# Ring re-cut from pairs of batches to single batches, with the final store split across the two hardware DMA queues

A Trainium2 kernel in raw Bass, reviewed for correctness before it was run.

## The reference

~~~python
import numpy as np
import jax
import jax.numpy as jnp
def _softmax(x, axis=-1):
    return jax.nn.softmax(x, axis=axis)
def _gelu(x):
    return jax.nn.gelu(x, approximate=True)
def _silu(x):
    return jax.nn.silu(x)
def _sigmoid(x):
    return jax.nn.sigmoid(x)
def _layernorm(x, axis=-1, eps=1e-05):
    m = jnp.mean(x, axis=axis, keepdims=True)
    v = jnp.var(x, axis=axis, keepdims=True)
    return (x - m) / jnp.sqrt(v + eps)
def _scatter_add(tgt, idx, src, axis=0):
    return tgt.at[idx].add(src)
def _segment_sum(src, seg, n):
    return jax.ops.segment_sum(src, seg, n)
kernel_name = 'mk_cond_resid_d1_seqx_r2_2180f5'
def setup_inputs(seed: int=0):
    np.random.seed(seed)
    _w = jnp.asarray
    def _rec_inputs():
        import jax
        import jax.numpy as jnp
        _rk = jax.random.key(seed)
        x = -7.109e-05 + 0.9999 * jax.random.normal(jax.random.fold_in(_rk, 1), (64, 128, 2048), jnp.float32)
        _lenS = 128 - jax.random.randint(jax.random.fold_in(_rk, 7), (64,), 0, max(1, 128 // 4) + 1, jnp.int32)
        _lenS2 = 128 - jax.random.randint(jax.random.fold_in(_rk, 8), (64,), 0, max(1, 128 // 4) + 1, jnp.int32)
        itok_B_0_15 = jax.random.randint(jax.random.fold_in(_rk, 11), (64,), 0, 16, jnp.int32)
        return (x, itok_B_0_15)
    x, itok_B_0_15 = _rec_inputs()
    def _L0_cond_setup():
        import jax, jax.numpy as jnp
        import numpy as np
        B, C, T = (64, 128, 2048)
        S, D = (16, 128)
        key = jax.random.key(seed)
        k1, k2, k3 = jax.random.split(key, 3)
        x = jax.random.normal(k1, (B, C, T), dtype=jnp.float32)
        condition = jax.random.randint(k2, (B,), 0, S, dtype=jnp.int64)
        bound = float(np.sqrt(6.0 / C))
        weights = jax.random.uniform(k3, (S, C, D), dtype=jnp.float32, minval=-bound, maxval=bound)
        return {'x': x, 'condition': condition, 'weights': weights}
    _L0_cond_all = _L0_cond_setup()
    _L0_cond_in = {k: v for k, v in _L0_cond_all.items() if k in ('weights',)}
    del _L0_cond_all
    return {'x': x, 'itok_B_0_15': itok_B_0_15, 'L0_cond_weights': _L0_cond_in['weights']}
def reference(x, itok_B_0_15, L0_cond_weights):
    import jax
    import jax.numpy as jnp
    def _L0_cond_ref(x, condition, weights):
        import jax, jax.numpy as jnp
        import numpy as np
        B, C, T = (64, 128, 2048)
        S, D = (16, 128)
        W = weights[condition]
        return jnp.einsum('bct,bcd->bdt', x, W)
    x = x + _L0_cond_ref(x, itok_B_0_15, L0_cond_weights)
    return x
_drawn_inputs = setup_inputs
def setup_inputs(seed=0):
    import zlib
    import numpy as np
    out = dict(_drawn_inputs(seed))
    spreads = {}
    factors = {}
    for name, (base, spread) in spreads.items():
        noise = np.random.default_rng([zlib.crc32(name.encode()), seed]).standard_normal(out[name].shape)
        drawn = base * np.exp(spread * noise) if base else spread * noise
        out[name] = jnp.asarray(drawn.astype(out[name].dtype))
    for name, factor in factors.items():
        out[name] = (out[name] * factor).astype(out[name].dtype)
    return out
~~~

## The kernel before

This version passed the check below.

~~~python
from contextlib import ExitStack
import concourse.bass as bass
from concourse import mybir
from concourse.alu_op_type import AluOpType
BANK_COLUMNS = 512
PSUM_BANKS = 8
STEPS = 8
PAIR = 2
RING_TURNS = 2
def conditioned_residual(nc, x, condition, weights, out):
    fp32 = mybir.dt.float32
    batches, channels, time = x.shape
    states, _, features = weights.shape
    turns = batches // STEPS
    matmuls = time // BANK_COLUMNS
    psum_slots = PSUM_BANKS // matmuls
    with ExitStack() as ctx:
        def sbuf(name, shape, dtype=fp32):
            return ctx.enter_context(nc.sbuf_tensor(name, shape, dtype))
        def sem(name):
            return ctx.enter_context(nc.semaphore(name))
        x_ring = sbuf("x_ring", [channels, RING_TURNS * STEPS * time])
        weight_table = sbuf("weight_table", [channels, states * features])
        chosen_weights = [sbuf(f"chosen_weights{u}", [channels, features]) for u in range(STEPS)]
        condition_row = sbuf("condition_row", [1, batches], condition.dtype)
        product = ctx.enter_context(nc.psum_tensor("product", [features, psum_slots, time], fp32))
        condition_loaded = sem("condition_loaded")
        table_loaded = sem("table_loaded")
        x_loaded = [sem(f"x_loaded{t}") for t in range(STEPS // PAIR)]
        out_stored = [sem(f"out_stored{t}") for t in range(STEPS // PAIR)]
        weights_chosen = sem("weights_chosen")
        product_done = sem("product_done")
        sum_done = sem("sum_done")
        def ring_column(turn, u):
            return (turn % RING_TURNS) * (STEPS * time) + u * time
        block = ctx.enter_context(nc.Block())
        @block.sync
        def _(sp):
            def load(turn, u):
                sp.dma_start(x_ring[:, bass.ds(ring_column(turn, u), PAIR * time)].rearrange("c (b t) -> c b t", b=PAIR),
                             x[bass.ds(turn * STEPS + u, PAIR)].rearrange("b c t -> c b t")
                             ).then_inc(x_loaded[u // PAIR], 16)
            for u in range(0, STEPS, PAIR):
                load(0, u)
            with sp.Fori(1, RING_TURNS) as turn:
                for u in range(0, STEPS, PAIR):
                    sp.wait_ge(x_loaded[u // PAIR], 16 * turn)
                    load(turn, u)
            with sp.Fori(RING_TURNS, turns) as turn:
                for u in range(0, STEPS, PAIR):
                    sp.wait_ge(x_loaded[u // PAIR], 16 * turn)
                    sp.wait_ge(out_stored[u // PAIR], 16 * (turn - RING_TURNS + 1))
                    load(turn, u)
        @block.gpsimd
        def _(pool):
            def choose(turn, u):
                state = pool.value_load(condition_row[0:1, bass.ds(turn * STEPS + u, 1)],
                                        min_val=0, max_val=states - 1)
                pool.tensor_copy(chosen_weights[u][:, :],
                                 weight_table[:, bass.ds(state * features, features)]
                                 ).then_inc(weights_chosen, 1)
            pool.wait_ge(condition_loaded, 16)
            pool.wait_ge(table_loaded, 16)
            for u in range(STEPS):
                choose(0, u)
            with pool.Fori(1, turns) as turn:
                for u in range(STEPS):
                    pool.wait_ge(product_done, (turn - 1) * STEPS + u + 1)
                    choose(turn, u)
        @block.tensor
        def _(pe):
            def multiply(turn, u):
                pe.wait_ge(x_loaded[u // PAIR], 16 * (turn + 1))
                pe.wait_ge(weights_chosen, turn * STEPS + u + 1)
                for m in range(matmuls):
                    last = pe.matmul(product[:, u % psum_slots, m * BANK_COLUMNS:(m + 1) * BANK_COLUMNS],
                                     chosen_weights[u][:, :],
                                     x_ring[:, bass.ds(ring_column(turn, u) + m * BANK_COLUMNS, BANK_COLUMNS)],
                                     start=True, stop=True)
                last.then_inc(product_done, 1)
            for u in range(STEPS):
                if u >= psum_slots:
                    pe.wait_ge(sum_done, u - psum_slots + 1)
                multiply(0, u)
            with pe.Fori(1, turns) as turn:
                for u in range(STEPS):
                    pe.wait_ge(sum_done, turn * STEPS + u - psum_slots + 1)
                    multiply(turn, u)
        @block.vector
        def _(dve):
            with dve.Fori(0, turns) as turn:
                for u in range(STEPS):
                    tile = x_ring[:, bass.ds(ring_column(turn, u), time)]
                    dve.wait_ge(product_done, turn * STEPS + u + 1)
                    dve.tensor_tensor(tile, product[:, u % psum_slots, :], tile,
                                      AluOpType.add).then_inc(sum_done, 1)
        @block.scalar
        def _(act):
            def store(turn, u):
                act.wait_ge(sum_done, turn * STEPS + u + PAIR)
                act.dma_start(out[bass.ds(turn * STEPS + u, PAIR)].rearrange("b c t -> c b t"),
                              x_ring[:, bass.ds(ring_column(turn, u), PAIR * time)].rearrange("c (b t) -> c b t", b=PAIR)
                              ).then_inc(out_stored[u // PAIR], 16)
            act.dma_start(condition_row[0:1, :], condition.rearrange("(o b) -> o b", o=1)
                          ).then_inc(condition_loaded, 16)
            act.dma_start(weight_table[:, :].rearrange("c (s d) -> c s d", s=states),
                          weights.rearrange("s c d -> c s d")).then_inc(table_loaded, 16)
            for u in range(0, STEPS, PAIR):
                store(0, u)
            with act.Fori(1, turns) as turn:
                for u in range(0, STEPS, PAIR):
                    act.wait_ge(out_stored[u // PAIR], 16 * turn)
                    store(turn, u)
            for u in range(0, STEPS, PAIR):
                act.wait_ge(out_stored[u // PAIR], 16 * turns)
def kernel(x, itok_B_0_15, L0_cond_weights):
    import numpy as np
    import concourse.bacc as bacc
    from concourse.bass_utils import run_bass_kernel_spmd
    nc = bacc.Bacc("TRN2", target_bir_lowering=False, num_devices=1)
    arrays = {
        "x": np.ascontiguousarray(x),
        "condition": np.ascontiguousarray(itok_B_0_15),
        "weights": np.ascontiguousarray(L0_cond_weights),
    }
    args = [nc.dram_tensor(name, a.shape, mybir.dt.from_np(a.dtype), kind="ExternalInput").ap()
            for name, a in arrays.items()]
    out = nc.dram_tensor("out", arrays["x"].shape, mybir.dt.float32, kind="ExternalOutput").ap()
    conditioned_residual(nc, *args, out)
    result = run_bass_kernel_spmd(nc, [arrays], core_ids=[0])
    return result.results[0]["out"]
~~~

## The change

The kernel adds to each batch of x its product with a weight matrix chosen by that batch's condition. This version moves one 1 MiB batch per DMA instead of two, keeping the 16-batch SBUF ring as four turns of four steps, so that stores can start sooner and slots free up earlier. To shorten the tail, the last batch's store is split in half: ScalarE issues the first half and SyncE, idle by then, issues the second.

~~~diff
--- before.py
+++ after.py
@@ -3,11 +3,10 @@
 from concourse import mybir
 from concourse.alu_op_type import AluOpType
 BANK_COLUMNS = 512
 PSUM_BANKS = 8
-STEPS = 8
-PAIR = 2
-RING_TURNS = 2
+STEPS = 4
+RING_TURNS = 4
 def conditioned_residual(nc, x, condition, weights, out):
     fp32 = mybir.dt.float32
     batches, channels, time = x.shape
     states, _, features = weights.shape
@@ -25,10 +24,11 @@
         condition_row = sbuf("condition_row", [1, batches], condition.dtype)
         product = ctx.enter_context(nc.psum_tensor("product", [features, psum_slots, time], fp32))
         condition_loaded = sem("condition_loaded")
         table_loaded = sem("table_loaded")
-        x_loaded = [sem(f"x_loaded{t}") for t in range(STEPS // PAIR)]
-        out_stored = [sem(f"out_stored{t}") for t in range(STEPS // PAIR)]
+        x_loaded = [sem(f"x_loaded{u}") for u in range(STEPS)]
+        out_stored = [sem(f"out_stored{u}") for u in range(STEPS)]
+        last_half = sem("last_half")
         weights_chosen = sem("weights_chosen")
         product_done = sem("product_done")
         sum_done = sem("sum_done")
         def ring_column(turn, u):
@@ -36,22 +36,28 @@
         block = ctx.enter_context(nc.Block())
         @block.sync
         def _(sp):
             def load(turn, u):
-                sp.dma_start(x_ring[:, bass.ds(ring_column(turn, u), PAIR * time)].rearrange("c (b t) -> c b t", b=PAIR),
-                             x[bass.ds(turn * STEPS + u, PAIR)].rearrange("b c t -> c b t")
-                             ).then_inc(x_loaded[u // PAIR], 16)
-            for u in range(0, STEPS, PAIR):
+                sp.dma_start(x_ring[:, bass.ds(ring_column(turn, u), time)],
+                             x[bass.ds(turn * STEPS + u, 1)].rearrange("b c t -> c (b t)")
+                             ).then_inc(x_loaded[u], 16)
+            for u in range(STEPS):
                 load(0, u)
             with sp.Fori(1, RING_TURNS) as turn:
-                for u in range(0, STEPS, PAIR):
-                    sp.wait_ge(x_loaded[u // PAIR], 16 * turn)
+                for u in range(STEPS):
+                    sp.wait_ge(x_loaded[u], 16 * turn)
                     load(turn, u)
             with sp.Fori(RING_TURNS, turns) as turn:
-                for u in range(0, STEPS, PAIR):
-                    sp.wait_ge(x_loaded[u // PAIR], 16 * turn)
-                    sp.wait_ge(out_stored[u // PAIR], 16 * (turn - RING_TURNS + 1))
+                for u in range(STEPS):
+                    sp.wait_ge(x_loaded[u], 16 * turn)
+                    sp.wait_ge(out_stored[u], 16 * (turn - RING_TURNS + 1))
                     load(turn, u)
+            last = turns - 1
+            sp.wait_ge(out_stored[STEPS - 1], 16 * last)
+            sp.wait_ge(sum_done, batches)
+            sp.dma_start(out[batches - 1, :, time // 2:time],
+                         x_ring[:, ring_column(last, STEPS - 1) + time // 2:ring_column(last, STEPS - 1) + time]
+                         ).then_inc(out_stored[STEPS - 1], 16)
         @block.gpsimd
         def _(pool):
             def choose(turn, u):
                 state = pool.value_load(condition_row[0:1, bass.ds(turn * STEPS + u, 1)],
@@ -69,9 +75,9 @@
                     choose(turn, u)
         @block.tensor
         def _(pe):
             def multiply(turn, u):
-                pe.wait_ge(x_loaded[u // PAIR], 16 * (turn + 1))
+                pe.wait_ge(x_loaded[u], 16 * (turn + 1))
                 pe.wait_ge(weights_chosen, turn * STEPS + u + 1)
                 for m in range(matmuls):
                     last = pe.matmul(product[:, u % psum_slots, m * BANK_COLUMNS:(m + 1) * BANK_COLUMNS],
                                      chosen_weights[u][:, :],
@@ -96,24 +102,33 @@
                                       AluOpType.add).then_inc(sum_done, 1)
         @block.scalar
         def _(act):
             def store(turn, u):
-                act.wait_ge(sum_done, turn * STEPS + u + PAIR)
-                act.dma_start(out[bass.ds(turn * STEPS + u, PAIR)].rearrange("b c t -> c b t"),
-                              x_ring[:, bass.ds(ring_column(turn, u), PAIR * time)].rearrange("c (b t) -> c b t", b=PAIR)
-                              ).then_inc(out_stored[u // PAIR], 16)
+                act.wait_ge(sum_done, turn * STEPS + u + 1)
+                act.dma_start(out[bass.ds(turn * STEPS + u, 1)].rearrange("b c t -> c (b t)"),
+                              x_ring[:, bass.ds(ring_column(turn, u), time)]
+                              ).then_inc(out_stored[u], 16)
             act.dma_start(condition_row[0:1, :], condition.rearrange("(o b) -> o b", o=1)
                           ).then_inc(condition_loaded, 16)
             act.dma_start(weight_table[:, :].rearrange("c (s d) -> c s d", s=states),
                           weights.rearrange("s c d -> c s d")).then_inc(table_loaded, 16)
-            for u in range(0, STEPS, PAIR):
+            for u in range(STEPS):
                 store(0, u)
-            with act.Fori(1, turns) as turn:
-                for u in range(0, STEPS, PAIR):
-                    act.wait_ge(out_stored[u // PAIR], 16 * turn)
+            with act.Fori(1, turns - 1) as turn:
+                for u in range(STEPS):
+                    act.wait_ge(out_stored[u], 16 * turn)
                     store(turn, u)
-            for u in range(0, STEPS, PAIR):
-                act.wait_ge(out_stored[u // PAIR], 16 * turns)
+            last = turns - 1
+            for u in range(STEPS - 1):
+                act.wait_ge(out_stored[u], 16 * last)
+                store(last, u)
+            act.wait_ge(sum_done, batches)
+            act.dma_start(out[batches - 1, :, 0:time // 2],
+                          x_ring[:, ring_column(last, STEPS - 1):ring_column(last, STEPS - 1) + time // 2]
+                          ).then_inc(last_half, 16)
+            act.wait_ge(last_half, 16)
+            for u in range(STEPS):
+                act.wait_ge(out_stored[u], 16 * turns)
 def kernel(x, itok_B_0_15, L0_cond_weights):
     import numpy as np
     import concourse.bacc as bacc
     from concourse.bass_utils import run_bass_kernel_spmd
~~~

## The check

The check is the build for the chip, then a run in the instruction-level simulator with its race detector on. The run must end, and the outputs must be finite and agree with the reference within bounds. The ways it can end:

A. it passes
B. a data race: two accesses to the same memory (SBUF, PSUM or DRAM) that nothing orders, a PSUM bank conflict among them
C. a semaphore race: a wait that different increments can meet, or an increment or clear that is not ordered with a wait and can change what the wait sees
D. deadlock or hang: instructions wait on each other for ever, whether the build finds the cycle, the simulator stops, or the run times out
E. NaN or inf turns up in an output or on the way
F. wrong values: finite, but they differ from the reference by more than the check allows
G. a read of memory that was never written or still holds another tile's data, or an access out of bounds
H. the build refuses the kernel: no space, an operand or instruction that the hardware rules do not allow, or a check of the builder such as low-precision accumulation
I. the chip stops the program with an error

## The review, before the run

Sizes: batches 64, `STEPS` 4, so `turns` is 16, `matmuls` 4 and `psum_slots` 2. `x_ring` is 4·4·2048 fp32, or 128 KiB per partition as before. With the 8 KiB table and 2 KiB of chosen weights it fits. The largest ring column is 3·8192 + 3·2048 + 2048 = 32768, exactly the end of the ring.

**Ring slots.** `load(turn, u)` for turn ≥ 4 overwrites the slot of turn − 4. It first waits `out_stored[u]` ≥ 16·(turn − 3), which means stores 0 to turn − 4 of that step are complete. That store followed `sum_done`, which followed the DVE add, which followed `product_done`. The matmul reads and the in-place add are therefore ordered before the reload. Turns 1–3 write fresh slots.

**x_loaded[u].** SP waits 16·turn before issuing load number turn, so one load per semaphore is in flight. PE waits 16·(turn + 1), so partial increments from a later load cannot meet that wait.

**PSUM.** Batch n uses slot n % 2, because `STEPS` is even. PE waits for `sum_done` ≥ n − 1, so batch n − 2 has been drained. Each slot covers four whole banks, so DVE and PE work on different banks.

**chosen_weights.** There are now four buffers. Pool waits for `product_done` ≥ (turn − 1)·4 + u + 1, the last matmul that read this buffer. PE waits for `weights_chosen` ≥ n + 1. Both are safe.

**out_stored.** For u = 0..2, ACT issues turns 0, 1–14 and 15, giving 16·16 = 256. For u = 3, ACT issues turns 0–14 (240) and SP adds 16, again 256. ACT's final wait is 256, so it is reachable and needs every store.

Two queues increment `out_stored[3]`. SP first runs `sp.wait_ge(out_stored[STEPS - 1], 16 * last)`, which is 240, so all ACT increments have landed before SP's begins. ACT's highest earlier wait on it is 224. SP's increment cannot help meet that wait. ACT's half uses its own `last_half`, which is waited at 16.

**Tail data.** Both halves wait for `sum_done` ≥ 64, the total DVE count. They read columns 30720–31743 and 31744–32767 of the ring. No load follows. The DRAM targets are disjoint column halves of batch 63 and together cover it. Their address spans interleave row by row, so a detector comparing only spans would complain, but one comparing bytes would not.

**Deadlock.** SP's tail waits come after its last load, and neither PE, DVE nor ACT's stores need anything SP does later. ACT waits on SP's half only at its end. No cycle is present.

**Shapes.** `rearrange("b c t -> c (b t)")` merges b and t, which are not adjacent in memory. It is legal only because b has size 1; a builder without that exemption would refuse it. The result is [128, 2048] on both sides, fp32, with 8 KiB rows and 128 partitions outermost. The loop bound `Fori(1, turns - 1)` covers turns 1–14, and the unrolled code covers 15.

**Numerics.** The fp32 matmul and add are unchanged, and each column group has a single matmul with `start=True, stop=True`. Every byte read is loaded first.

Semaphore totals rise from 128 to 256. No stated limit is broken.

The place that deserves the least trust is the split tail: the shared `out_stored[3]` and the interleaved halves in DRAM. The size-1 merge comes next. The 240 wait and the disjoint columns close the first.

Chances: A 0.86, B 0.04, C 0.03, D 0.01, E 0.005, F 0.01, G 0.01, H 0.03, I 0.005.

Forecast: A.

## The result

The version passed the check.

## Why

The run ended, the race detector raised nothing, and the values agreed with the reference. The lines below explain why. No run shown takes one of them out of this version, so every slip described is not run.

**Two queues on one semaphore.** ScalarE raises `out_stored[3]` for turns 0 to 14, which gives 15·16 = 240. SyncE adds the last 16 with its half store. `sp.wait_ge(out_stored[STEPS - 1], 16 * last)` makes SyncE wait for exactly 240, so every ScalarE increment has landed before SyncE's DMA is issued.

ScalarE's earlier waits on this semaphore stop at 16·14 = 224, and its last one is 256, which needs all the increments.

Without that wait there would be room for trouble. The load of batch 63 needs only 16·(15 − 4 + 1) = 192 on `out_stored[3]`. `sum_done` could therefore reach 64 while the stores of turns 12 to 14 are still pending. SyncE's 16 could then help meet ScalarE's wait for 224 in place of an unfinished store, a semaphore race.

Writing `16 * turns` there would hang instead. SyncE would wait for 256 with only 240 available, and ScalarE would wait at its end for SyncE's 16.

**ScalarE's half.** It raises `last_half`, not `out_stored[3]`, so the two halves never add to the same count. `act.wait_ge(last_half, 16)` keeps the program from ending before that half has landed.

**The last tile.** Both halves wait for `sum_done` at `batches`. VectorE raises it once per batch, 16·4 = 64 times, so 64 means the add of batch 63 is complete. The halves cover ring columns 30720–31743 and 31744–32767, and disjoint columns of batch 63 in DRAM. ScalarE's loop stops at `turns - 1` and the unrolled stores run over `STEPS - 1`, so no full store of batch 63 overlaps them.

**Ring reuse.** From turn 4 on, `sp.wait_ge(out_stored[u], 16 * (turn - RING_TURNS + 1))` waits for the store of turn − 4, which itself followed that batch's add. The matmuls and the add have therefore finished with the slot before it is loaded again. A wait 16 lower would let the load overwrite a tile whose store is still reading it.

**Loads.** SyncE waits for 16·turn before issuing load number turn on a step's semaphore. Only one load per semaphore is in flight, and TensorE's wait for 16·(turn + 1) cannot be met before that load has landed.

**PSUM.** `u % psum_slots` equals n % 2 for batch n only because `STEPS` is even. TensorE's wait for n − 1 on `sum_done` covers batch n − 2, the last user of that slot. With `STEPS` at 3, batches 2 and 3 would both use slot 0, and batch 3 would wait only for batches 0 and 1.

**The builder.** The pass shows that `rearrange("b c t -> c (b t)")` is accepted here with b of size 1, and that halves interleaved row by row in DRAM raise no race. It does not show by which rule either is allowed, nor that a larger b would build. It also says nothing of whether the new version is faster.

## On a chip

The pass leaves speed open: the Trainium skill's page "DMA: Bandwidth & Descriptors" says DMAs issued from SP and ACT run on the same 16 DMA engines, so splitting the last store may save little beyond issue time. The same page says only the full increment of 16 means the data has landed; the code waits for full counts throughout, but nothing shown is a run on a chip.

## The review in hindsight

The review was right. The deciding step was counting `out_stored[3]` by issuer, 240 from ScalarE and 16 from SyncE, and setting SyncE's wait for 240 beside ScalarE's highest earlier wait, 224. That showed the shared semaphore was handed over after one queue had finished raising it.

One small overstatement remains. The review said a detector "comparing only spans would complain" about the interleaved halves, yet closed by saying "the 240 wait and the disjoint columns close the first". Disjoint columns settle the memory question, but not how the detector compares accesses. The run settled that no race is raised here and that the size-1 merge builds, though not by which rule.

## What to carry to other kernels

When a second queue takes over part of a store, count each semaphore by issuer and check that the newcomer's increment cannot help meet a wait in place of an unfinished store of the first queue. The Trainium skill's DMA page warns that two DMAs in flight on one semaphore can meet a wait early, so look for a wait at the exact handover count or a separate semaphore. When the step count changes, recheck every modulus tied to it, such as the PSUM slot index across the turn boundary.
